# Eight adjacency passes of a graph network, with one sigmoid-gated pass

A Trainium2 kernel in raw Bass, and a series of changes to it. Each change is traced through the code, then its result is given.

The kernel multiplies node features by a 4096 x 4096 adjacency in eight passes, and pass 6 weighs the adjacency by sigmoid gates. The sync engine loads two-block steps into a_ring; for each step the scalar engine writes the fp16 high half a_hi and the vector engine the remainder a_lo, both in rings of four slots. For each unit the tensor engine issues high_products, which read a_hi, and low_products, which read a_lo, into acc or spare. Epilogues on the tensor, scalar and vector engines turn finished sums into the features of the next pass, at unit numbers fixed in DUE_AT. Every order between engines is an explicit semaphore count: s_ahi, s_alo, s_ghi and s_glo announce halves, and s_unit counts finished units.

## The inputs

The reference program's inputs, by name, type and shape:

~~~text
x: float32 [4096, 128]
adj: float32 [4096, 4096]
L0_gnn_W1: float32 [128, 128]
L0_gnn_f1: float32 [4096]
L0_gnn_W2: float32 [128, 128]
L0_gnn_f2: float32 [4096]
L1_gnn_weight: float32 [256, 128]
L2_gnn_W_msg: float32 [128, 128]
L2_gnn_b_msg: float32 [128]
L2_gnn_W_q: float32 [128, 128]
L2_gnn_W_k: float32 [128, 128]
L2_gnn_gate_bias: float32 []
L2_gnn_W_upd: float32 [256, 128]
L2_gnn_b_upd: float32 [128]
L2_gnn_ln_gamma: float32 [128]
L2_gnn_ln_beta: float32 [128]
L3_gnn_W: float32 [128, 128]
L3_gnn_b: float32 [128]
~~~

## The kernel

This version passes the check below.

~~~python
from collections import namedtuple
from contextlib import ExitStack
import concourse.bass as bass
from concourse import mybir
P = 128
N = 4096
F = 128
NB = N // P
CH = 1024
NC = N // CH
CB = CH // P
SJ = 2
STEPS = NB // SJ
LOADS = 5
RING = 4
BANK = 512
HALVES = CH // BANK
HB = CB // HALVES
PASSES = 8
GATED = 6
AHEAD = 4
LONE_LOGITS = 5
A_EXP = 10
G_EXP = 12
Y_EXP = [3, -2, 0, -5, 5, 2, 5, 5]
Q_EXP, K_EXP = -3, 4
LN_EPS = 1e-5
RSQRT_GUESS = 0x5F3759DF
G_RING = 4
NEWTON = 3
ALU = mybir.AluOpType
ACT = mybir.ActivationFunctionType
AX = mybir.AxisListType.X
F32 = mybir.dt.float32
F16 = mybir.dt.float16
UP, DOWN = [0, 1, 2, 3], [3, 2, 1, 0]
ORDER = {0: UP, 1: UP, 2: DOWN, 3: UP, 4: DOWN, 5: UP, 6: UP, 7: UP, 8: DOWN}
WHOLE = (1, 7)
HALF = (2, 3, 4, 5, 8)
AHEAD_OF = (1, 2, 3, 4, 7)
LATE = (4,)
SAVED_IN = {(2, 0): 1, (3, 0): 1, (3, 1): 1, (2, 3): 2, (1, 3): 2, (0, 3): 2, (0, 2): 2, (1, 0): 3, (2, 1): 3,
            (3, 2): 3, (1, 2): 4, (0, 1): 4, (3, 3): 3, (2, 2): 3, (1, 1): 4, (0, 0): 4}
SQUARE_SLOTS = 4
GATED_ORDER = {0: [1, 2, 0, 3], 1: [0, 2, 3, 1], 2: [0, 1, 3, 2], 3: [0, 1, 2, 3]}
PER_CHUNK = {
    "rows": {0: 1, 1: 1, 2: 1, 3: 1, 4: 2, 5: 5, 6: 1, 7: 2, 8: 2},
    "x_T": {4: 1, 5: 1},
    "relu_z": {2: 1},
    "val": {1: 1, 3: 1, 4: 1, 5: 1, 6: 1},
    "nonlin": {6: 1, 7: 1, 8: 1},
    "swished": {7: 1, 8: 1},
    "resid": {6: 1, 8: 1},
    "ln": {4: 1, 5: 1, 6: 2, 8: 1},
    "msg": {5: 1},
    "qk": {5: 2},
}
def nth(stage, p, k, run=0):
    per = PER_CHUNK[stage]
    return NC * sum(n for q, n in per.items() if q < p) + per[p] * k + run + 1
OWN, BOTH, TAIL = "own", "own and next, step by step", "own, then next"
GROUP = STEPS // NC
Block = namedtuple("Block", "p k i j mode")
def blocks_of(p):
    o = ORDER[p]
    both, last = (BOTH, TAIL) if p in AHEAD_OF else (OWN, OWN)
    if p == GATED:
        at = [(k, j, OWN) for k in range(NC) for j in GATED_ORDER[k]]
    elif p in WHOLE:
        at = [(0, 0, OWN), (0, 1, OWN), (0, 2, OWN), (1, 1, OWN), (0, 3, OWN), (1, 2, OWN), (1, 3, OWN), (1, 0, both),
              (2, 2, OWN), (2, 3, OWN), (2, 0, both), (2, 1, both), (3, 3, OWN), (3, 0, both), (3, 1, both),
              (3, 2, last)]
    else:
        at = [(1, 1, OWN), (0, 0, OWN), (1, 0, OWN if p in LATE else last), (2, 2, OWN), (2, 0, both), (2, 1, both),
              (3, 3, OWN), (3, 0, both), (3, 1, both), (3, 2, last)]
        if p - 1 in LATE:
            at.insert(3, (2, 3, OWN))
    return [Block(p, k, o[k], o[j], mode) for k, j, mode in at]
Step = namedtuple("Step", "n p k i j0")
Unit = namedtuple("Unit", "step use s first last")
def plan():
    steps, units = [], []
    for p in range(1, PASSES + 1):
        for b in blocks_of(p):
            group = [Step(len(steps) + t, p, b.k, b.i, (b.j * GROUP + t) * SJ) for t in range(GROUP)]
            steps += group
            if p == GATED:
                units += [(st, "own", s) for st in group for s in range(SJ)]
            elif b.mode == BOTH:
                units += [(st, use, None) for st in group for use in ("own", "next")]
            else:
                units += [(st, "own", None) for st in group]
                if b.mode == TAIL:
                    units += [(st, "next", None) for st in group]
    key = [(st.p, st.k, use) for st, use, _ in units]
    first, last = {}, {}
    for n, x in enumerate(key):
        first.setdefault(x, n)
        last[x] = n
    return steps, [Unit(st, use, s, first[x] == n, last[x] == n) for n, ((st, use, s), x) in enumerate(zip(units, key))]
STREAM, UNITS = plan()
FIRST_USE, LAST_USE, SUM_DONE = {}, {}, {}
for _n, _u in enumerate(UNITS):
    FIRST_USE.setdefault(_u.step.n, _n)
    LAST_USE[_u.step.n] = _n
    SUM_DONE[_u.step.p, _u.step.k, _u.use] = _n
PLAIN_BEFORE = [sum(st.p != GATED for st in STREAM[:n]) for n in range(len(STREAM) + 1)]
GATED_FROM = PLAIN_BEFORE.index(PLAIN_BEFORE[-1] - sum(st.p > GATED for st in STREAM))
SQUARED = [st.n for st in STREAM if SAVED_IN.get((st.i, st.j0 * P // CH)) == st.p]
SQUARED_BEFORE = [sum(n < m for n in SQUARED) for m in range(len(STREAM) + 1)]
SAVED = sorted((p, k) for p, k, use in SUM_DONE if use == "next")
LAST_GATED = 10 + GATED
LENGTH = {0: 1, 1: 4, 2: 3, 3: 3, 4: 7, 5: 10, 6: 23, 7: 4, 8: 9, LAST_GATED: 14}
def timing(p, k):
    return LAST_GATED if (p, k) == (GATED, NC - 1) else p
def epilogues():
    out = [(0, k, k) for k in range(NC)]
    for p in range(1, PASSES + 1):
        for k in range(NC):
            q, kk, before = out[-1]
            out.append((p, k, max(SUM_DONE[p, k, "own"] + 1, before + LENGTH[timing(q, kk)])))
    return out[:-1]
EPILOGUES = epilogues()
def epilogue_by_unit():
    at = {}
    for p, k in SAVED:
        at.setdefault(SUM_DONE[p, k, "next"] + 1, []).append((p, k, "save"))
    for p, k, start in EPILOGUES:
        for t in range(LENGTH[timing(p, k)] + 1):
            at.setdefault(start + t, []).append((p, k, t))
    return at
DUE_AT = epilogue_by_unit()
THE_END = max(DUE_AT)
def build(nc, adj, x, xt, W1, f1, W2, f2, Wcat, W_msg, b_msg, W_qT, W_kT, gate_bias, W_upd, b_upd, ln_g,
          ln_b, W3, b3, out):
    with ExitStack() as ctx:
        def sb(name, shape, dt=F32):
            return ctx.enter_context(nc.sbuf_tensor(name, shape, dt))
        def sem(name):
            return ctx.enter_context(nc.semaphore(name))
        a_ring = sb("a_ring", [P, LOADS, SJ, CH])
        a_hi = sb("a_hi", [P, RING, SJ, CH], F16)
        a_lo = sb("a_lo", [P, RING, SJ, CH], F16)
        y_hi = sb("y_hi", [P, 2, N], F16)
        y_lo = sb("y_lo", [P, 2, N], F16)
        x_rows = sb("x_rows", [P, NB, F])
        x_T = sb("x_T", [P, N])
        squares = sb("squares", [P, SQUARE_SLOTS, SJ * CH])
        qT_hi, qT_lo, kT_hi, kT_lo = [squares[:, t, :].bitcast(F16) for t in range(SQUARE_SLOTS)]
        gates = sb("gates", [P, G_RING, CH])
        z_T = sb("z_T", [P, CH])
        val = sb("val", [P, CB, F])
        tmp = sb("tmp", [P, CB, F])
        tmp_T = tmp[:, :, :].rearrange("p b f -> p (b f)")
        xn = sb("xn", [P, CB, F])
        xn_T = xn[:, :, :].rearrange("p b f -> p (b f)")
        bn = sb("bn", [P, CB, 6])
        moments = sb("moments", [P, CB, 2])
        stats = sb("stats", [P, 3, CB])
        ident = sb("ident", [P, P])
        w1, w2, w3 = sb("w1", [P, F]), sb("w2", [P, F]), sb("w3", [P, F])
        wcat, wupd = sb("wcat", [P, 2, F]), sb("wupd", [P, 2, F])
        wmsg, w_qk = sb("wmsg", [P, F]), sb("w_qk", [P, F])
        wqT, wkT = tmp[:, 0, :], tmp[:, 1, :]
        f1c, f2c = sb("f1c", [P, NB]), sb("f2c", [P, NB])
        bmsg, gbias, b3c = sb("bmsg", [P, 1]), sb("gbias", [P, 1]), sb("b3c", [P, 1])
        bupd, gam, bet = sb("bupd", [P, F]), sb("gam", [P, F]), sb("bet", [P, F])
        acc = ctx.enter_context(nc.psum_tensor("acc", [P, 2, CH], F32))
        spare = ctx.enter_context(nc.psum_tensor("spare", [P, CH], F32))
        rows = ctx.enter_context(nc.psum_tensor("rows", [P, CB, F], F32))
        s_small = sem("small_loaded")
        s_w1, s_x = sem("w1_loaded"), sem("x_loaded")
        s_xt = [sem(f"xt_loaded{i}") for i in range(NC)]
        s_a = [sem(f"a_loaded{i}") for i in range(LOADS)]
        s_id0, s_id = sem("ident_zero"), sem("ident_ready")
        s_ahi, s_alo, s_unit = sem("a_hi_ready"), sem("a_lo_ready"), sem("unit_multiplied")
        s_lg, s_pr = sem("logits_ready"), sem("probs_ready")
        s_save = sem("squares_to_save")
        s_stored = [sem(f"squares_stored{i}") for i in range(SQUARE_SLOTS)]
        s_g, s_glo = sem("gates_ready"), sem("g_lo_ready")
        s_ghi = sem("g_hi_ready")
        s_rows, s_xT = sem("rows_written"), sem("x_T_saved")
        s_zt, s_val, s_nl, s_sw = sem("z_T_ready"), sem("val_ready"), sem("nonlinearity_done"), sem("swish_done")
        s_res = sem("residual_added")
        s_bn, s_moments, s_var = sem("ln_bn"), sem("ln_moments"), sem("ln_var")
        s_scaled, s_ln = sem("ln_gain_applied"), sem("ln_done")
        s_guess, s_newton = sem("ln_guess"), sem("ln_newton")
        s_yhi, s_y = sem("y_hi_ready"), sem("y_ready")
        s_saved, s_zrelu = sem("next_sums_saved"), sem("z_T_relu_done")
        s_wqk_product, s_wqk = sem("w_qk_product"), sem("w_qk_ready")
        s_msg, s_qkhi, s_qk = sem("m_T_ready"), sem("qk_hi_ready"), sem("qk_ready")
        s_half, s_out, s_last_out = sem("half_of_last_multiplied"), sem("out_stored"), sem("last_halves_stored")
        saved_squares = nc.dram_tensor("saved_squares", (NC, STEPS, P, SJ, CH), F32, kind="Internal").ap()
        small = [(w2[:], W2), (w3[:], W3), (wmsg[:], W_msg), (wqT, W_qT),
                 (wkT, W_kT), (wcat[:, :, :], Wcat.rearrange("(t k) n -> k t n", t=2)),
                 (wupd[:, :, :], W_upd.rearrange("(t k) n -> k t n", t=2)), (f1c[:], f1), (f2c[:], f2),
                 (bmsg[:], b_msg.rearrange("(k a) -> k a", a=1)), (gbias[:], gate_bias.partition_broadcast(P)),
                 (bupd[:], b_upd.partition_broadcast(P)), (gam[:], ln_g.partition_broadcast(P)),
                 (bet[:], ln_b.partition_broadcast(P)), (b3c[:], b3.rearrange("(k a) -> k a", a=1))]
        SMALL = 16 * len(small)
        def blk(t, b):
            return t[:, b * P:(b + 1) * P]
        def over_blocks(v):
            return v[:, :].unsqueeze(1).to_broadcast([P, CB, F])
        def over_features(v):
            return v.unsqueeze(2).to_broadcast([P, CB, F])
        def normalised(p, k, run=0):
            return xn[:, :, :] if p == GATED and run == 0 else x_chunk(p, k)
        def x_chunk(p, k):
            i = ORDER[p][k]
            return x_rows[:, i * CB:(i + 1) * CB, :]
        def x_T_chunk(p, k):
            i = ORDER[p][k]
            return x_T[:, i * CH:(i + 1) * CH]
        def y_chunk(y, p, k):
            i = ORDER[p][k]
            return y[:, p % 2, i * CH:(i + 1) * CH]
        def flat(v):
            return v.rearrange("p b f -> p (b f)")
        def y_ready(p, j):
            return NC * p + ORDER[p].index(j) + 1
        def epilogue(stages, since, until):
            for n in range(since, until + 1):
                for p, k, t in DUE_AT.get(n, []):
                    for stage in stages.get(timing(p, k), {}).get(t, []):
                        stage(p, k)
            return max(since, until + 1)
        def freed(st):
            return LAST_USE[st.n - RING] + 1 if st.n >= RING else 0
        def loaded(st):
            return a_ring[:, st.n % LOADS, :, :]
        def slot(t, st):
            return t[:, st.n % RING, :, :]
        def half(v, h):
            return v[:, h * HB:(h + 1) * HB, :]
        def half_T(v, h):
            return v[:, h * BANK:(h + 1) * BANK]
        def last(stage, n):
            return nth(stage, PASSES, NC - 1) - 1 + n
        def part(i):
            return gates[:, i, :]
        def gated_index(st, s):
            return (st.n - GATED_FROM) * SJ + s
        def square_slot(st):
            return SQUARED_BEFORE[st.n] % SQUARE_SLOTS
        def slot_free(u):
            before = STREAM[GATED_FROM + u // SJ - RING]
            return LAST_USE[before.n] + 1 - (SJ - 1 - u % SJ if before.p == GATED else 0)
        def in_idle_sums(u):
            return u % NB >= LONE_LOGITS and (u - LONE_LOGITS) % 2 == 0
        def logits_of(u):
            return acc[:, (u // NB + 1) % 2, :] if in_idle_sums(u) else spare[:, :]
        def logits_before(u):
            v = u - 1
            while v >= 0 and in_idle_sums(v) != in_idle_sums(u):
                v -= 1
            return v if in_idle_sums(u) is False or v // NB == u // NB else -1
        def takes_over(p, k):
            return (p - 1, NC - 1 - k) in SAVED
        def back(p):
            return 2.0 ** -((G_EXP if p == GATED else A_EXP) + Y_EXP[p - 1])
        def buffers_free(eng, p, k):
            if p == PASSES and k:
                eng.wait_ge(s_ln, nth("ln", p, k - 1))
            else:
                eng.wait_ge(s_y, NC * p + k)
            if p in (4, 5) and (p, k) != (4, 0):
                q, kk = (p, k - 1) if k else (p - 1, NC - 1)
                eng.wait_ge(s_xT, nth("x_T", q, kk))
        def y_source(p, k):
            if p in (0, 2, 5, 7):
                return flat(rows[:, :, :])
            return flat(val[:, :, :]) if p in (1, 3) else flat(normalised(p, k, 1))
        block = ctx.enter_context(nc.Block())
        @block.sync
        def _(sp):
            def load(st):
                if st.n >= LOADS:
                    before = STREAM[st.n - LOADS]
                    if before.p == GATED:
                        sp.wait_ge(s_g, gated_index(before, SJ - 1) + 1)
                    else:
                        sp.wait_ge(s_alo, PLAIN_BEFORE[before.n] + 1)
                        if before.n in SQUARED:
                            sp.wait_ge(s_save, SQUARED_BEFORE[before.n] + 1)
                source = adj
                if st.p == GATED:
                    source = saved_squares
                    if st.n == GATED_FROM:
                        for t in range(SQUARE_SLOTS):
                            sp.wait_ge(s_stored[t], 16 * len(SQUARED) // SQUARE_SLOTS)
                sp.dma_start(loaded(st), source[st.i, st.j0 // SJ]).then_inc(s_a[st.n % LOADS], 16)
                if st.n >= LOADS and before.n in SQUARED:
                    sp.dma_start(saved_squares[before.i, before.j0 // SJ],
                                 squares[:, square_slot(before), :].rearrange("p (s c) -> p s c", s=SJ)
                                 ).then_inc(s_stored[square_slot(before)], 16)
            for ic in range(NC):
                sp.dma_start(x_T[:, ic * CH:(ic + 1) * CH], xt[:, ic * CH:(ic + 1) * CH]).then_inc(s_xt[ic], 16)
                load(STREAM[ic])
            for st in STREAM[NC:]:
                load(st)
            for h in range(HALVES):
                sp.wait_ge(s_ln, last("ln", h + 1))
                first = ORDER[PASSES][NC - 1] * CB + h * HB
                sp.dma_start(out[:, first:first + HB, :], x_rows[:, first:first + HB, :]).then_inc(s_last_out, 16)
            sp.wait_ge(s_out, 16 * (NC - 1))
            sp.wait_ge(s_last_out, 16 * HALVES)
        @block.tensor
        def _(pe):
            def transposes(source):
                for b in range(CB):
                    last = pe.transpose(rows[:, b, :], source(b), ident[:, :])
                last.then_inc(s_rows, 1)
            def by_node(*terms):
                for b in range(CB):
                    for t, (left, right) in enumerate(terms):
                        last = pe.matmul(rows[:, b, :], blk(left, b), right, start=(t == 0), stop=(t == len(terms) - 1))
                last.then_inc(s_rows, 1)
            def by_feature(weight, right):
                for h in range(HALVES):
                    last = pe.matmul(flat(rows[:, :, :])[:, h * BANK:(h + 1) * BANK], weight,
                                     right[:, h * BANK:(h + 1) * BANK], start=True, stop=True)
                last.then_inc(s_rows, 1)
            def project(p, k):
                if p == 0:
                    pe.wait_ge(s_xt[k], 16)
                    if k:
                        pe.wait_ge(s_y, k)
                elif p == 2:
                    pe.wait_ge(s_zrelu, nth("relu_z", p, k))
                else:
                    pe.wait_ge(s_zt, NC * (p - 1) + k + 1)
                if p == 1 and k == 0:
                    pe.wait_ge(s_id, 1)
                    pe.wait_ge(s_small, SMALL)
                if p in (1, 3, 4):
                    transposes(lambda b: blk(z_T, b))
                elif p == 5:
                    by_node((x_T_chunk(p, k), wcat[:, 0, :]), (z_T, wcat[:, 1, :]))
                elif p == 6:
                    by_node((x_T_chunk(p, k), wupd[:, 0, :]), (z_T, wupd[:, 1, :]))
                elif p == 0:
                    by_node((x_T_chunk(p, k), w1[:, :]))
                elif p == 2:
                    by_node((z_T, w2[:, :]))
                else:
                    by_feature(w3[:], z_T)
            def swished_rows(p, k):
                pe.wait_ge(s_sw, nth("swished", p, k))
                transposes(lambda b: blk(xn_T, b))
            def x_transposes(p, k):
                pe.wait_ge(s_ln, nth("ln", p, k))
                transposes(lambda b: normalised(p, k)[:, b, :])
            def messages(p, k):
                pe.wait_ge(s_xT, nth("x_T", p, k))
                by_feature(wmsg[:], x_T_chunk(p, k))
            def query_key_weights(p, k):
                if k == 0:
                    pe.wait_ge(s_small, SMALL)
                    pe.matmul(spare[:, :F], wqT, wkT, start=True, stop=True).then_inc(s_wqk_product, 1)
            def queries(p, k):
                pe.wait_ge(s_msg, nth("msg", p, k))
                by_feature(w_qk[:], tmp_T)
            def message_rows(p, k):
                pe.wait_ge(s_qk, nth("qk", p, k, 1))
                transposes(lambda b: blk(tmp_T, b))
            stages = {
                0: {0: [project]},
                1: {2: [project, query_key_weights]},
                2: {2: [project]},
                3: {1: [project]},
                4: {1: [project], 7: [x_transposes]},
                5: {1: [project], 5: [x_transposes], 6: [messages], 7: [queries], 9: [message_rows]},
                6: {3: [project]},
                7: {1: [project], 3: [swished_rows]},
                8: {2: [project], 3: [swished_rows]},
                LAST_GATED: {1: [project]},
            }
            at = 0
            def blocks_in(unit):
                return range(SJ) if unit.s is None else [unit.s]
            def high_products(unit, halves=range(HALVES)):
                st = unit.step
                y_pass = st.p - 1 if unit.use == "own" else st.p
                sums = acc[:, st.k % 2, :] if unit.use == "own" else spare[:, :]
                for s in blocks_in(unit):
                    begins = unit.first and s == (unit.s or 0)
                    for y in (y_hi, y_lo):
                        for h in halves:
                            mm = pe.matmul(sums[:, h * BANK:(h + 1) * BANK], blk(y[:, y_pass % 2, :], st.j0 + s),
                                           slot(a_hi, st)[:, s, h * BANK:(h + 1) * BANK],
                                           start=(begins and y is y_hi), stop=False)
                return mm
            def low_products(unit, halves=range(HALVES)):
                st = unit.step
                y_pass = st.p - 1 if unit.use == "own" else st.p
                sums = acc[:, st.k % 2, :] if unit.use == "own" else spare[:, :]
                for s in blocks_in(unit):
                    for h in halves:
                        mm = pe.matmul(sums[:, h * BANK:(h + 1) * BANK], blk(y_hi[:, y_pass % 2, :], st.j0 + s),
                                       slot(a_lo, st)[:, s, h * BANK:(h + 1) * BANK],
                                       start=False, stop=(unit.last and s == SJ - 1))
                return mm
            def logit(u):
                st = STREAM[GATED_FROM + u // SJ]
                j = st.j0 + u % SJ
                before = logits_before(u)
                if before >= 0:
                    pe.wait_ge(s_pr, before + 1)
                if u % NB == LONE_LOGITS:
                    pe.wait_ge(s_zt, NC * (GATED - 1) + st.k)
                if j % CB == 0 and st.k == 0:
                    pe.wait_ge(s_qk, nth("qk", 5, ORDER[5].index(j // CB), 1 if u == 0 else 0))
                if u % NB == 0 and st.k:
                    pe.wait_ge(s_qk, nth("qk", 5, ORDER[5].index(st.i), 1))
                for t, (k, q) in enumerate([(kT_hi, qT_hi), (kT_hi, qT_lo), (kT_lo, qT_hi)]):
                    for h in range(HALVES):
                        mm = pe.matmul(logits_of(u)[:, h * BANK:(h + 1) * BANK], blk(k, j),
                                       q[:, st.i * CH + h * BANK:st.i * CH + (h + 1) * BANK],
                                       start=(t == 0), stop=(t == 2))
                mm.then_inc(s_lg, 1)
            pe.wait_ge(s_w1, 16)
            for n, unit in enumerate(UNITS[:-GROUP]):
                at = epilogue(stages, at, n)
                if 0 <= n - FIRST_USE[GATED_FROM] + AHEAD < NB * NC:
                    logit(n - FIRST_USE[GATED_FROM] + AHEAD)
                st = unit.step
                if st.p == GATED:
                    pe.wait_ge(s_ghi, gated_index(st, unit.s) + 1)
                elif FIRST_USE[st.n] == n:
                    pe.wait_ge(s_ahi, PLAIN_BEFORE[st.n] + 1)
                if unit.first and unit.use == "own" and (st.p, st.k) not in ((1, 0), (1, 1)):
                    pe.wait_ge(s_zt, NC * (st.p - 1) + st.k - 1)
                if unit.first and unit.use == "next" and not SAVED.index((st.p, st.k)):
                    pe.wait_ge(s_wqk, 1)
                if unit.first and unit.use == "next" and SAVED.index((st.p, st.k)):
                    pe.wait_ge(s_saved, SAVED.index((st.p, st.k)))
                if st.j0 % CB == 0 and not unit.s:
                    pe.wait_ge(s_y, y_ready(st.p - 1 if unit.use == "own" else st.p, st.j0 // CB))
                high_products(unit)
                if st.p == GATED:
                    pe.wait_ge(s_glo, gated_index(st, unit.s) + 1)
                elif FIRST_USE[st.n] == n:
                    pe.wait_ge(s_alo, PLAIN_BEFORE[st.n] + 1)
                low_products(unit).then_inc(s_unit, 1)
            epilogue(stages, at, THE_END)
            def half_step(t, h):
                unit = UNITS[t - GROUP]
                if h == 0:
                    pe.wait_ge(s_ahi, PLAIN_BEFORE[unit.step.n] + 1)
                high_products(unit, [h])
                if h == 0:
                    pe.wait_ge(s_alo, PLAIN_BEFORE[unit.step.n] + 1)
                return low_products(unit, [h])
            def project_half(h):
                pe.wait_ge(s_zt, NC * PASSES - 1 + h + 1)
                pe.matmul(half_T(flat(rows[:, :, :]), h), w3[:], half_T(z_T, h), start=True,
                          stop=True).then_inc(s_rows, 1)
            def swished_half(h):
                pe.wait_ge(s_sw, last("swished", h + 1))
                for b in range(h * HB, (h + 1) * HB):
                    mm = pe.transpose(rows[:, b, :], blk(xn_T, b), ident[:, :])
                mm.then_inc(s_rows, 1)
            for t, h in [(0, 0), (1, 0), (0, 1), (2, 0), (1, 1)]:
                half_step(t, h)
            half_step(3, 0).then_inc(s_half, 1)
            half_step(2, 1)
            project_half(0)
            half_step(3, 1).then_inc(s_half, 1)
            swished_half(0)
            project_half(1)
            swished_half(1)
        @block.scalar
        def _(act):
            act.dma_start(w1[:], W1).then_inc(s_w1, 16)
            def evacuate(p, k):
                if not takes_over(p, k):
                    act.wait_ge(s_unit, SUM_DONE[p, k, "own"] + 1)
                    buffers_free(act, p, k)
                    act.activation(z_T[:, :], acc[:, k % 2, :], ACT.Copy, scale=back(p)).then_inc(s_zt, 1)
            def save_sums(p, k):
                i = ORDER[p][k]
                act.wait_ge(s_unit, SUM_DONE[p, k, "next"] + 1)
                act.wait_ge(s_zt, NC * (p - 1) + k + 1)
                act.activation(part(i), spare[:, :], ACT.Copy, scale=back(p + 1)).then_inc(s_saved, 1)
            def relu_z(p, k):
                act.wait_ge(s_zt, NC * (p - 1) + k + 1)
                act.activation(z_T[:, :], z_T[:, :], ACT.Relu).then_inc(s_zrelu, 1)
            def y_high(p, k):
                if p in (0, 2, 5, 7):
                    act.wait_ge(s_rows, nth("rows", p, k, PER_CHUNK["rows"][p] - 1))
                elif p in (1, 3):
                    act.wait_ge(s_val, nth("val", p, k))
                else:
                    act.wait_ge(s_ln, nth("ln", p, k, PER_CHUNK["ln"][p] - 1))
                act.activation(y_chunk(y_hi, p, k), y_source(p, k), ACT.Copy, scale=2.0 ** Y_EXP[p]).then_inc(s_yhi, 1)
            def save_x_T(p, k):
                act.wait_ge(s_rows, nth("rows", p, k, 1))
                act.activation(x_T_chunk(p, k), flat(rows[:, :, :]), ACT.Copy).then_inc(s_xT, 1)
            def save_m_T(p, k):
                act.wait_ge(s_rows, nth("rows", p, k, 2))
                act.activation(tmp_T, flat(rows[:, :, :]), ACT.Identity, bias=bmsg[:, 0:1]).then_inc(s_msg, 1)
            def save_w_qk(p, k):
                if k == 0:
                    act.wait_ge(s_wqk_product, 1)
                    act.activation(w_qk[:], spare[:, :F], ACT.Copy).then_inc(s_wqk, 1)
            def qk_high(run, dst, exp):
                def go(p, k):
                    i = ORDER[p][k]
                    if k == 0 and not run:
                        for t in range(SQUARE_SLOTS):
                            act.wait_ge(s_stored[t], 16 * len(SQUARED) // SQUARE_SLOTS)
                    if run:
                        act.wait_ge(s_rows, nth("rows", p, k, 3))
                    else:
                        act.wait_ge(s_msg, nth("msg", p, k))
                    act.activation(dst[:, i * CH:(i + 1) * CH], flat(rows[:, :, :]) if run else tmp_T, ACT.Copy,
                                   scale=2.0 ** exp).then_inc(s_qkhi, 1)
                return go
            def relu(p, k):
                act.wait_ge(s_val, nth("val", p, k))
                act.activation(val[:, :, :], val[:, :, :], ACT.Relu).then_inc(s_nl, 1)
            def sigmoid(p, k):
                act.wait_ge(s_rows, nth("rows", p, k))
                act.activation(tmp_T, flat(rows[:, :, :]), ACT.Sigmoid, bias=b3c[:, 0:1]).then_inc(s_nl, 1)
            stages = {
                0: {0: [y_high]},
                1: {0: [evacuate], 1: [save_w_qk], 2: [y_high]},
                2: {0: [evacuate, relu_z], 2: [y_high]},
                3: {0: [evacuate], 2: [y_high]},
                4: {0: [evacuate], 5: [y_high], 7: [save_x_T]},
                5: {0: [evacuate], 5: [save_x_T], 6: [save_m_T], 7: [qk_high(0, kT_hi, K_EXP)],
                    8: [qk_high(1, qT_hi, Q_EXP)], 9: [y_high]},
                6: {1: [evacuate], 6: [relu], 23: [y_high]},
                7: {0: [evacuate], 2: [sigmoid], 3: [y_high]},
                8: {0: [evacuate], 2: [sigmoid]},
                LAST_GATED: {0: [evacuate], 3: [relu], 14: [y_high]},
            }
            for p in AHEAD_OF:
                stages[p]["save"] = [save_sums]
            at = 0
            def split_high(st):
                act.wait_ge(s_a[st.n % LOADS], 16 * (st.n // LOADS + 1))
                if st.n >= RING:
                    act.wait_ge(s_unit, freed(st))
                act.activation(slot(a_hi, st), loaded(st), ACT.Copy, scale=2.0 ** A_EXP).then_inc(s_ahi, 1)
                if st.n in SQUARED:
                    n = SQUARED_BEFORE[st.n]
                    if n >= SQUARE_SLOTS:
                        act.wait_ge(s_stored[square_slot(st)], 16 * (n // SQUARE_SLOTS))
                    act.activation(squares[:, square_slot(st), :].rearrange("p (s c) -> p s c", s=SJ), loaded(st),
                                   ACT.Square).then_inc(s_save, 1)
            def gate_high(u):
                st = STREAM[GATED_FROM + u // SJ]
                act.wait_ge(s_g, u + 1)
                act.wait_ge(s_unit, slot_free(u))
                act.activation(slot(a_hi, st)[:, u % SJ, :], gates[:, u % G_RING, :], ACT.Copy).then_inc(s_ghi, 1)
            for st in STREAM:
                if st.p != GATED:
                    at = epilogue(stages, at, freed(st))
                    split_high(st)
                    continue
                for s in range(SJ):
                    u = gated_index(st, s)
                    at = epilogue(stages, at, FIRST_USE[st.n] + s - AHEAD + 1)
                    act.wait_ge(s_lg, u + 1)
                    if u >= G_RING:
                        act.wait_ge(s_glo, u - G_RING + 1)
                    elif u == 0:
                        act.wait_ge(s_zt, NC * (GATED - 1) - 1)
                    act.activation(gates[:, u % G_RING, :], logits_of(u), ACT.Sigmoid, bias=gbias[:, 0:1],
                                   scale=2.0 ** -(Q_EXP + K_EXP) * F ** -0.5).then_inc(s_pr, 1)
                    if u >= 1:
                        gate_high(u - 1)
                    if u == NB * NC - 1:
                        gate_high(u)
            epilogue(stages, at, THE_END)
            for h in range(HALVES):
                act.wait_ge(s_half, h + 1)
                if h == 0:
                    buffers_free(act, PASSES, NC - 1)
                act.activation(half_T(z_T, h), half_T(acc[:, (NC - 1) % 2, :], h), ACT.Copy,
                               scale=back(PASSES)).then_inc(s_zt, 1)
                act.wait_ge(s_rows, last("rows", 1 if h == 0 else 3))
                act.activation(half_T(tmp_T, h), half_T(flat(rows[:, :, :]), h), ACT.Sigmoid,
                               bias=b3c[:, 0:1]).then_inc(s_nl, 1)
        @block.vector
        def _(dve):
            def take_over(p, k):
                if takes_over(p, k):
                    i = ORDER[p][k]
                    dve.wait_ge(s_unit, SUM_DONE[p, k, "own"] + 1)
                    buffers_free(dve, p, k)
                    dve.wait_ge(s_saved, SAVED.index((p - 1, ORDER[p - 1].index(i))) + 1)
                    dve.scalar_tensor_tensor(out=z_T[:, :], in0=acc[:, k % 2, :], scalar=back(p), in1=part(i),
                                             op0=ALU.mult, op1=ALU.add).then_inc(s_zt, 1)
            def y_low(p, k):
                dve.wait_ge(s_yhi, NC * p + k + 1)
                dve.scalar_tensor_tensor(out=y_chunk(y_lo, p, k), in0=y_source(p, k), scalar=2.0 ** Y_EXP[p],
                                         in1=y_chunk(y_hi, p, k), op0=ALU.mult, op1=ALU.subtract).then_inc(s_y, 1)
            def values(p, k):
                i = ORDER[p][k]
                dve.wait_ge(s_rows, nth("rows", p, k))
                if p == 1 and k == 0:
                    dve.wait_ge(s_small, SMALL)
                if p == 4 and k == 0:
                    dve.wait_ge(s_x, 16)
                if p in (1, 3):
                    right, op = over_features((f1c if p == 1 else f2c)[:, i * CB:(i + 1) * CB]), ALU.mult
                elif p in (4, 5):
                    right, op = x_chunk(p, k), ALU.add
                else:
                    right, op = over_blocks(bupd), ALU.add
                dve.tensor_tensor(val[:, :, :], rows[:, :, :], right, op).then_inc(s_val, 1)
            def swish(p, k):
                dve.wait_ge(s_nl, nth("nonlin", p, k))
                dve.scalar_tensor_tensor(out=xn_T, in0=flat(rows[:, :, :]), scalar=b3c[:, 0:1], in1=tmp_T, op0=ALU.add,
                                         op1=ALU.mult).then_inc(s_sw, 1)
            def residual(p, k):
                if p == GATED:
                    dve.wait_ge(s_ln, nth("ln", p, k, 0))
                else:
                    dve.wait_ge(s_rows, nth("rows", p, k, 1))
                update = xn if p == GATED else rows
                dve.tensor_tensor(val[:, :, :], update[:, :, :], x_chunk(p, k), ALU.add).then_inc(s_res, 1)
            def moments_of(blocks, before):
                for b in blocks:
                    dve.bn_stats(bn[:, b, :], val[:, b, :]).then_inc(s_bn, 1)
                dve.wait_ge(s_bn, before + len(blocks))
                for b in blocks:
                    dve.bn_aggr(moments[:, b, :], bn[:, b, :]).then_inc(s_moments, 1)
            def rstd_of(blocks, moments_done, n):
                var, r, t = [stats[:, v, blocks[0]:blocks[-1] + 1] for v in range(3)]
                as_int = lambda v: v.bitcast(mybir.dt.int32)
                dve.wait_ge(s_moments, moments_done)
                dve.tensor_scalar(var, moments[:, blocks[0]:blocks[-1] + 1, 1], LN_EPS, None,
                                  ALU.add).then_inc(s_var, 1)
                dve.wait_ge(s_var, n)
                dve.tensor_scalar(as_int(r), as_int(var), -0.5, float(RSQRT_GUESS), ALU.mult,
                                  ALU.add).then_inc(s_guess, 1)
                dve.wait_ge(s_guess, n)
                for step in range(NEWTON):
                    done = 3 * (NEWTON * (n - 1) + step)
                    if step:
                        dve.wait_ge(s_newton, done)
                    dve.tensor_tensor(t, r, r, ALU.mult).then_inc(s_newton, 1)
                    dve.wait_ge(s_newton, done + 1)
                    dve.scalar_tensor_tensor(out=t, in0=t, scalar=-0.5, in1=var, op0=ALU.mult,
                                             op1=ALU.mult).then_inc(s_newton, 1)
                    dve.wait_ge(s_newton, done + 2)
                    dve.scalar_tensor_tensor(out=r, in0=t, scalar=1.5, in1=r, op0=ALU.add,
                                             op1=ALU.mult).then_inc(s_newton, 1)
            def ln_moments(run, ready, stage):
                def go(p, k):
                    dve.wait_ge(ready, nth(stage, p, k))
                    moments_of(range(CB), CB * (nth("ln", p, k, run) - 1))
                return go
            def ln_rstd(run):
                def go(p, k):
                    n = nth("ln", p, k, run)
                    rstd_of(range(CB), CB * n, n)
                return go
            def normalise_blocks(blocks, dst, n):
                dve.wait_ge(s_newton, 3 * NEWTON * n)
                for b in blocks:
                    op = dve.tensor_scalar(dst(b), val[:, b, :], moments[:, b, 0:1], stats[:, 1, b:b + 1], ALU.subtract,
                                           ALU.mult)
                op.then_inc(s_ln, 1)
            def normalise(run):
                def go(p, k):
                    normalise_blocks(range(CB), lambda b: normalised(p, k, run)[:, b, :], nth("ln", p, k, run))
                return go
            def normalise_affine(p, k):
                n = nth("ln", p, k, 0)
                dve.wait_ge(s_newton, 3 * NEWTON * n)
                for b in range(CB):
                    dve.scalar_tensor_tensor(out=xn[:, b, :], in0=val[:, b, :], scalar=moments[:, b, 0:1], in1=gam[:, :],
                                             op0=ALU.subtract, op1=ALU.mult).then_inc(s_scaled, 1)
                for b in range(CB):
                    dve.wait_ge(s_scaled, CB * (nth("resid", p, k) - 1) + b + 1)
                    op = dve.scalar_tensor_tensor(out=xn[:, b, :], in0=xn[:, b, :], scalar=stats[:, 1, b:b + 1],
                                                  in1=bet[:, :], op0=ALU.mult, op1=ALU.add)
                op.then_inc(s_ln, 1)
            def qk_low(run, hi, lo, exp):
                def go(p, k):
                    i = ORDER[p][k]
                    dve.wait_ge(s_qkhi, nth("qk", p, k, run))
                    dve.scalar_tensor_tensor(out=lo[:, i * CH:(i + 1) * CH],
                                             in0=flat(rows[:, :, :]) if run else tmp_T, scalar=2.0 ** exp,
                                             in1=hi[:, i * CH:(i + 1) * CH], op0=ALU.mult,
                                             op1=ALU.subtract).then_inc(s_qk, 1)
                return go
            stages = {
                0: {0: [y_low]},
                1: {0: [take_over], 1: [values], 2: [y_low]},
                2: {0: [take_over], 2: [y_low]},
                3: {0: [take_over], 1: [values], 2: [y_low]},
                4: {0: [take_over], 1: [values, ln_moments(0, s_val, "val"), ln_rstd(0), normalise(0)], 5: [y_low]},
                5: {0: [take_over], 1: [values], 2: [ln_moments(0, s_val, "val"), ln_rstd(0), normalise(0)],
                    7: [qk_low(0, kT_hi, kT_lo, K_EXP)], 8: [qk_low(1, qT_hi, qT_lo, Q_EXP)], 9: [y_low]},
                6: {5: [values], 8: [ln_moments(0, s_nl, "nonlin")], 10: [ln_rstd(0)], 12: [normalise_affine],
                    15: [residual], 17: [ln_moments(1, s_res, "resid")], 20: [ln_rstd(1)], 21: [normalise(1)],
                    23: [y_low]},
                7: {2: [swish], 3: [y_low]},
                8: {0: [take_over], 2: [swish], 4: [residual], 5: [ln_moments(0, s_res, "resid")], 6: [ln_rstd(0), normalise(0)]},
                LAST_GATED: {2: [values], 4: [ln_moments(0, s_nl, "nonlin")], 5: [ln_rstd(0)], 6: [normalise_affine],
                    8: [residual], 10: [ln_moments(1, s_res, "resid")], 11: [ln_rstd(1), normalise(1)], 14: [y_low]},
            }
            at = 0
            def split_low(st):
                dve.wait_ge(s_ahi, PLAIN_BEFORE[st.n] + 1)
                dve.scalar_tensor_tensor(out=slot(a_lo, st).rearrange("p s c -> p (s c)"),
                                         in0=loaded(st).rearrange("p s c -> p (s c)"), scalar=2.0 ** A_EXP,
                                         in1=slot(a_hi, st).rearrange("p s c -> p (s c)"), op0=ALU.mult,
                                         op1=ALU.subtract).then_inc(s_alo, 1)
            def gate_low(u):
                st = STREAM[GATED_FROM + u // SJ]
                dve.wait_ge(s_ghi, u + 1)
                dve.tensor_tensor(slot(a_lo, st)[:, u % SJ, :], gates[:, u % G_RING, :], slot(a_hi, st)[:, u % SJ, :],
                                  ALU.subtract).then_inc(s_glo, 1)
            for st in STREAM:
                if st.p != GATED:
                    at = epilogue(stages, at, freed(st))
                    split_low(st)
                    continue
                for s in range(SJ):
                    u = gated_index(st, s)
                    at = epilogue(stages, at, FIRST_USE[st.n] + s - AHEAD + 1)
                    dve.wait_ge(s_pr, u + 1)
                    dve.wait_ge(s_a[st.n % LOADS], 16 * (st.n // LOADS + 1))
                    dve.scalar_tensor_tensor(out=gates[:, u % G_RING, :], in0=gates[:, u % G_RING, :],
                                             scalar=2.0 ** G_EXP, in1=loaded(st)[:, s, :], op0=ALU.mult,
                                             op1=ALU.mult).then_inc(s_g, 1)
                    if u >= 1:
                        gate_low(u - 1)
                    if u == NB * NC - 1:
                        gate_low(u)
            epilogue(stages, at, THE_END)
            def swish_half(h):
                dve.wait_ge(s_nl, last("nonlin", h + 1))
                dve.scalar_tensor_tensor(out=half_T(xn_T, h), in0=half_T(flat(rows[:, :, :]), h), scalar=b3c[:, 0:1],
                                         in1=half_T(tmp_T, h), op0=ALU.add, op1=ALU.mult).then_inc(s_sw, 1)
            def moments_half(h):
                dve.wait_ge(s_rows, last("rows", 2 if h == 0 else 4))
                dve.tensor_tensor(half(val, h), half(rows, h), half(x_chunk(PASSES, NC - 1), h),
                                  ALU.add).then_inc(s_res, 1)
                dve.wait_ge(s_res, last("resid", h + 1))
                moments_of(range(h * HB, (h + 1) * HB), CB * last("ln", 0) + h * HB)
            def rstd_half(h):
                rstd_of(range(h * HB, (h + 1) * HB), CB * last("ln", 0) + (h + 1) * HB, last("ln", h + 1))
            def normalise_half(h):
                first = ORDER[PASSES][NC - 1] * CB
                normalise_blocks(range(h * HB, (h + 1) * HB), lambda b: x_rows[:, first + b, :], last("ln", h + 1))
            swish_half(0)
            moments_half(0)
            swish_half(1)
            rstd_half(0)
            normalise_half(0)
            moments_half(1)
            rstd_half(1)
            normalise_half(1)
        @block.gpsimd
        def _(pool):
            pool.memset(ident[:, :], 0.0).then_inc(s_id0, 1)
            pool.wait_ge(s_id0, 1)
            pool.affine_select(out=ident[:, :], in_=ident[:, :], compare_op=ALU.not_equal, fill=1.0, base=0,
                               pattern=[[-1, P]], channel_multiplier=1).then_inc(s_id, 1)
            def store(p, k):
                i = ORDER[p][k]
                pool.wait_ge(s_ln, nth("ln", p, k))
                pool.dma_start(out[:, i * CB:(i + 1) * CB, :], x_chunk(p, k)).then_inc(s_out, 16)
            stages = {8: {6: [store]}}
            at = 0
            pool.wait_ge(s_alo, RING)
            for dst, src in small:
                pool.dma_start(dst, src).then_inc(s_small, 16)
            pool.wait_ge(s_alo, STEPS * NC)
            pool.dma_start(x_rows[:, :, :], x).then_inc(s_x, 16)
            epilogue(stages, at, THE_END)
def kernel(**inputs):
    import numpy as np
    import concourse.bacc as bacc
    from concourse.bass_utils import run_bass_kernel_spmd
    def columns(v):
        return np.ascontiguousarray(v.reshape(NB, P).T)
    adj = np.asarray(inputs["adj"])
    x = np.asarray(inputs["x"])
    laid_out = {
        "adj": np.ascontiguousarray(adj.reshape(NC, CH, STEPS, SJ, P).transpose(0, 2, 4, 3, 1)),
        "x": np.ascontiguousarray(x.reshape(NB, P, F).transpose(1, 0, 2)),
        "xt": np.ascontiguousarray(x.T),
        "W1": np.asarray(inputs["L0_gnn_W1"]), "f1": columns(np.asarray(inputs["L0_gnn_f1"])),
        "W2": np.asarray(inputs["L0_gnn_W2"]), "f2": columns(np.asarray(inputs["L0_gnn_f2"])),
        "Wcat": np.asarray(inputs["L1_gnn_weight"]),
        "W_msg": np.asarray(inputs["L2_gnn_W_msg"]), "b_msg": np.asarray(inputs["L2_gnn_b_msg"]),
        "W_qT": np.ascontiguousarray(np.asarray(inputs["L2_gnn_W_q"]).T),
        "W_kT": np.ascontiguousarray(np.asarray(inputs["L2_gnn_W_k"]).T),
        "gate_bias": np.asarray(inputs["L2_gnn_gate_bias"]).reshape(1),
        "W_upd": np.asarray(inputs["L2_gnn_W_upd"]), "b_upd": np.asarray(inputs["L2_gnn_b_upd"]),
        "ln_g": np.asarray(inputs["L2_gnn_ln_gamma"]), "ln_b": np.asarray(inputs["L2_gnn_ln_beta"]),
        "W3": np.asarray(inputs["L3_gnn_W"]), "b3": np.asarray(inputs["L3_gnn_b"]),
    }
    nc = bacc.Bacc("TRN2", target_bir_lowering=False, num_devices=1)
    arrays, args = {}, {}
    for name, a in laid_out.items():
        arrays[f"{name}_dram"] = a
        args[name] = nc.dram_tensor(f"{name}_dram", a.shape, mybir.dt.from_np(a.dtype), kind="ExternalInput").ap()
    args["out"] = nc.dram_tensor("out_dram", (P, NB, F), F32, kind="ExternalOutput").ap()
    build(nc, **args)
    r = run_bass_kernel_spmd(nc, [arrays], core_ids=[0])
    return np.ascontiguousarray(r.results[0]["out_dram"].transpose(1, 0, 2)).reshape(N, F)
~~~

## The check

Each version is built for the chip and then run in the instruction-level simulator with its race detector on. The run must end, and the outputs must be finite and agree with the reference within bounds. A version can fail by a data race (a PSUM bank conflict among them), a semaphore race, a deadlock, NaN or inf, wrong values, a read of memory that it has not written, or a refusal by the build. The simulator fills memory that was never written with NaN and refuses most reads of bytes that still belong to an earlier tile.

## Change 1, to the kernel above

~~~diff
--- before.py
+++ after.py
@@ -174,6 +174,7 @@
         s_a = [sem(f"a_loaded{i}") for i in range(LOADS)]
         s_id0, s_id = sem("ident_zero"), sem("ident_ready")
         s_ahi, s_alo, s_unit = sem("a_hi_ready"), sem("a_lo_ready"), sem("unit_multiplied")
+        s_hi_used = sem("high_half_multiplied")
         s_lg, s_pr = sem("logits_ready"), sem("probs_ready")
         s_save = sem("squares_to_save")
         s_stored = [sem(f"squares_stored{i}") for i in range(SQUARE_SLOTS)]
@@ -437,7 +438,7 @@
                     pe.wait_ge(s_saved, SAVED.index((st.p, st.k)))
                 if st.j0 % CB == 0 and not unit.s:
                     pe.wait_ge(s_y, y_ready(st.p - 1 if unit.use == "own" else st.p, st.j0 // CB))
-                high_products(unit)
+                high_products(unit).then_inc(s_hi_used, 1)
                 if st.p == GATED:
                     pe.wait_ge(s_glo, gated_index(st, unit.s) + 1)
                 elif FIRST_USE[st.n] == n:
@@ -542,7 +543,7 @@
             def split_high(st):
                 act.wait_ge(s_a[st.n % LOADS], 16 * (st.n // LOADS + 1))
                 if st.n >= RING:
-                    act.wait_ge(s_unit, freed(st))
+                    act.wait_ge(s_hi_used, freed(st))
                 act.activation(slot(a_hi, st), loaded(st), ACT.Copy, scale=2.0 ** A_EXP).then_inc(s_ahi, 1)
                 if st.n in SQUARED:
                     n = SQUARED_BEFORE[st.n]
@@ -553,7 +554,7 @@
             def gate_high(u):
                 st = STREAM[GATED_FROM + u // SJ]
                 act.wait_ge(s_g, u + 1)
-                act.wait_ge(s_unit, slot_free(u))
+                act.wait_ge(s_hi_used, slot_free(u))
                 act.activation(slot(a_hi, st)[:, u % SJ, :], gates[:, u % G_RING, :], ACT.Copy).then_inc(s_ghi, 1)
             for st in STREAM:
                 if st.p != GATED:
@@ -709,6 +710,8 @@
             at = 0
             def split_low(st):
                 dve.wait_ge(s_ahi, PLAIN_BEFORE[st.n] + 1)
+                if st.n >= RING:
+                    dve.wait_ge(s_unit, freed(st))
                 dve.scalar_tensor_tensor(out=slot(a_lo, st).rearrange("p s c -> p (s c)"),
                                          in0=loaded(st).rearrange("p s c -> p (s c)"), scalar=2.0 ** A_EXP,
                                          in1=slot(a_hi, st).rearrange("p s c -> p (s c)"), op0=ALU.mult,
@@ -716,6 +719,7 @@
             def gate_low(u):
                 st = STREAM[GATED_FROM + u // SJ]
                 dve.wait_ge(s_ghi, u + 1)
+                dve.wait_ge(s_unit, slot_free(u))
                 dve.tensor_tensor(slot(a_lo, st)[:, u % SJ, :], gates[:, u % G_RING, :], slot(a_hi, st)[:, u % SJ, :],
                                   ALU.subtract).then_inc(s_glo, 1)
             for st in STREAM:
~~~

The change counts finished high products in s_hi_used, makes split_high and gate_high wait on it instead of s_unit, and adds s_unit waits to split_low and gate_low. Two things are to be checked: whether split_low and gate_low have finished reading an a_hi slot before split_high or gate_high rewrites it, and whether low_products has finished with an a_lo slot before it is rewritten.

split_low(5) reads a_hi slot 5 % 4 = 1 and raises s_alo to 6. split_high(9) rewrites slot 1 after two waits, s_a[4] at 32 and s_hi_used at freed(9) = 6. The load of step 9 waited for s_alo at 5, which is split_low(4). The sixth s_hi_used comes from high_products of unit 5, issued ahead of that unit's wait for s_alo at 6. The scalar engine's own last link, y_high(0, 3), reaches through project(0, 3) to s_y at 3, and y_low(0, 2) stands in front of split_low(5) in the vector queue. No line orders the read by split_low(5) before the write by split_high(9), so a_hi is raced. gate_high(u) is ordered: it follows logits issued behind low_products that waited for the earlier s_glo or s_alo.

low_products raises s_unit, and split_low waits for it at `freed(st)`, gate_low at `slot_free(u)`. Each a_lo rewrite therefore follows its last product; the race lies in a_hi alone.

Verdict: it fails with a data race.

Result: the version failed with a data race.

~~~text
RaceCondition: Single-core race (core 0)
WRITE(a_hi) without proper synchronization with prior op READ(a_hi) which is DVE instruction #9, but this WRITE is only synchronized with DVE instructions through #8.
Prior Instruction I-11824 : DVE TensorScalarPtr wait:S[unit_multiplied]>=2 out=[dt.float16@a_lo_set+2048:[[8192, 128], [1, 2048]]] in=[dt.float32@a_ring_set:[[10240, 128], [1, 2048]], 1024, dt.float16@a_hi_set+2048:[[8192, 128], [1, 2048]]] op0=AluOpType.mult reverse0=False op1=AluOpType.subtract reverse1=False apply_transpose=False is_tensor_scalar_addr=False is_scalar_tensor_tensor=True is_tensor_tensor_scan=False negate_second_output=False  update:S[a_lo_ready]++1
[cut]
~~~

## Change 2, to the kernel above

~~~diff
--- before.py
+++ after.py
@@ -174,6 +174,7 @@
         s_a = [sem(f"a_loaded{i}") for i in range(LOADS)]
         s_id0, s_id = sem("ident_zero"), sem("ident_ready")
         s_ahi, s_alo, s_unit = sem("a_hi_ready"), sem("a_lo_ready"), sem("unit_multiplied")
+        s_hi_used = sem("high_half_multiplied")
         s_lg, s_pr = sem("logits_ready"), sem("probs_ready")
         s_save = sem("squares_to_save")
         s_stored = [sem(f"squares_stored{i}") for i in range(SQUARE_SLOTS)]
@@ -267,6 +268,11 @@
             if p in (4, 5) and (p, k) != (4, 0):
                 q, kk = (p, k - 1) if k else (p - 1, NC - 1)
                 eng.wait_ge(s_xT, nth("x_T", q, kk))
+        def low_half_made(eng, n, s):
+            if STREAM[n].p == GATED:
+                eng.wait_ge(s_glo, gated_index(STREAM[n], s) + 1)
+            else:
+                eng.wait_ge(s_alo, PLAIN_BEFORE[n] + 1)
         def y_source(p, k):
             if p in (0, 2, 5, 7):
                 return flat(rows[:, :, :])
@@ -437,7 +443,7 @@
                     pe.wait_ge(s_saved, SAVED.index((st.p, st.k)))
                 if st.j0 % CB == 0 and not unit.s:
                     pe.wait_ge(s_y, y_ready(st.p - 1 if unit.use == "own" else st.p, st.j0 // CB))
-                high_products(unit)
+                high_products(unit).then_inc(s_hi_used, 1)
                 if st.p == GATED:
                     pe.wait_ge(s_glo, gated_index(st, unit.s) + 1)
                 elif FIRST_USE[st.n] == n:
@@ -553,7 +559,8 @@
             def gate_high(u):
                 st = STREAM[GATED_FROM + u // SJ]
                 act.wait_ge(s_g, u + 1)
-                act.wait_ge(s_unit, slot_free(u))
+                act.wait_ge(s_hi_used, slot_free(u))
+                low_half_made(act, st.n - RING, u % SJ)
                 act.activation(slot(a_hi, st)[:, u % SJ, :], gates[:, u % G_RING, :], ACT.Copy).then_inc(s_ghi, 1)
             for st in STREAM:
                 if st.p != GATED:
@@ -709,6 +716,8 @@
             at = 0
             def split_low(st):
                 dve.wait_ge(s_ahi, PLAIN_BEFORE[st.n] + 1)
+                if st.n >= RING:
+                    dve.wait_ge(s_unit, freed(st))
                 dve.scalar_tensor_tensor(out=slot(a_lo, st).rearrange("p s c -> p (s c)"),
                                          in0=loaded(st).rearrange("p s c -> p (s c)"), scalar=2.0 ** A_EXP,
                                          in1=slot(a_hi, st).rearrange("p s c -> p (s c)"), op0=ALU.mult,
@@ -716,6 +725,7 @@
             def gate_low(u):
                 st = STREAM[GATED_FROM + u // SJ]
                 dve.wait_ge(s_ghi, u + 1)
+                dve.wait_ge(s_unit, slot_free(u))
                 dve.tensor_tensor(slot(a_lo, st)[:, u % SJ, :], gates[:, u % G_RING, :], slot(a_hi, st)[:, u % SJ, :],
                                   ALU.subtract).then_inc(s_glo, 1)
             for st in STREAM:
~~~

The change makes gate_high wait on s_hi_used and low_half_made instead of s_unit, and has split_low and gate_low wait on s_unit. Two things are to be checked: whether every reader of the earlier contents of an a_hi half is done when gate_high rewrites it, and whether the s_unit wait in gate_low can always be met while the tensor engine waits on s_glo.

Passes 1 to 5 make 228 steps and 320 units, so gated half u is unit 320 + u. An a_hi half is read by high_products and by split_low or gate_low; low_products reads a_lo. gate_high(u) waits for s_hi_used at slot_free(u): 317 for u = 0, 321 for u = 8, which unit 320 raises. The count sits on the last matmul of high_products, and the Trainium skill, under "TensorE: Matmul & The Clock Gate", states that matmuls end in program order. low_half_made waits for s_glo at u - 7, raised by gate_low(u - 8), or for u < 8 for the s_alo of split_low. Both readers are done.

The tensor engine stops for s_glo at u + 1 inside unit 320 + u, with every earlier unit issued, so s_unit reaches 320 + u. gate_low(u) needs 313 + u, or at most 320 for u < 8, so the wait is met without that unit. The wait in split_low counts units that use no step after st.n - 1, so it is met as well.

Verdict: it passes the check.

Result: the version passed the check.

## Change 3, on top of change 2

~~~diff
--- before.py
+++ after.py
@@ -548,7 +548,8 @@
             def split_high(st):
                 act.wait_ge(s_a[st.n % LOADS], 16 * (st.n // LOADS + 1))
                 if st.n >= RING:
-                    act.wait_ge(s_unit, freed(st))
+                    act.wait_ge(s_hi_used, freed(st))
+                    low_half_made(act, st.n - RING, SJ - 1)
                 act.activation(slot(a_hi, st), loaded(st), ACT.Copy, scale=2.0 ** A_EXP).then_inc(s_ahi, 1)
                 if st.n in SQUARED:
                     n = SQUARED_BEFORE[st.n]
@@ -559,8 +560,7 @@
             def gate_high(u):
                 st = STREAM[GATED_FROM + u // SJ]
                 act.wait_ge(s_g, u + 1)
-                act.wait_ge(s_hi_used, slot_free(u))
-                low_half_made(act, st.n - RING, u % SJ)
+                act.wait_ge(s_unit, slot_free(u))
                 act.activation(slot(a_hi, st)[:, u % SJ, :], gates[:, u % G_RING, :], ACT.Copy).then_inc(s_ghi, 1)
             for st in STREAM:
                 if st.p != GATED:
~~~

The change makes split_high wait on s_hi_used and low_half_made instead of s_unit, and returns gate_high to its s_unit wait. Two things are to be checked: whether split_high's waits cover both halves of an a_hi slot, for plain and gated previous steps alike, and whether split_low writes a_lo only after low_products of the step RING earlier has finished.

split_high rewrites both halves of a slot. Behind a plain step, step 9 waits for s_hi_used at freed(9) = 6 and s_alo at PLAIN_BEFORE[5] + 1 = 6; split_low(5) reads the whole slot in one instruction. Behind gated steps come steps 292 to 295. Step 292 waits for s_hi_used at 442, which counts units 440 and 441, the two halves of step 288. Its low_half_made, with `SJ - 1`, waits for s_glo at 122, which counts gate_low(120) and gate_low(121). Both halves are covered. The last step needs 572, and the loop over `UNITS[:-GROUP]` raises exactly 572.

split_low waits for s_unit at `freed(st)`, which low_products raises. LAST_USE is the later of the own and next uses, and for a gated step its second half, so a_lo is free. Units up to that count use no step after st.n - 1, so the wait can be met. gate_high waits for s_unit at `slot_free(u)`, and the low_products counted there had waited for s_alo or s_glo, so its rewrite is ordered too.

Verdict: it passes the check.

Result: the version passed the check.
